# A change to a kernel

A Trainium2 kernel in Tile for eight cores. Each change is traced through the code before it is run; then its result is given, and at the end why.

## The inputs

From the reference program:

~~~python
kernel_name = 'mk_flamingo_gated_d1_seqx_r4_88210a'
~~~

The reference program's inputs, by name, type and shape, before any split over the cores:

~~~text
x: bfloat16 [4, 512, 512]
ctx_1024: bfloat16 [4, 512, 256]
g_xattn: bfloat16 [1]
g_ffn: bfloat16 [1]
L0_xattn_in_proj_w: bfloat16 [512, 256]
L0_xattn_conv_w: bfloat16 [512, 4]
L0_xattn_conv_b: bfloat16 [512]
L0_xattn_x_proj_w: bfloat16 [48, 512]
L0_xattn_dt_proj_w: bfloat16 [512, 16]
L0_xattn_dt_proj_b: bfloat16 [512]
L0_xattn_A_log: bfloat16 [512, 16]
L0_xattn_D: bfloat16 [512]
L0_ffn_gate_w: bfloat16 [8, 512]
L0_ffn_wd: bfloat16 [8, 128, 512]
L0_ffn_bd: bfloat16 [8, 128]
L0_ffn_wu: bfloat16 [8, 512, 128]
L0_ffn_bu: bfloat16 [8, 512]
L0_ffn_ws_d: bfloat16 [128, 512]
L0_ffn_bs_d: bfloat16 [128]
L0_ffn_ws_u: bfloat16 [512, 128]
L0_ffn_bs_u: bfloat16 [512]
~~~

## The kernel

This version passes the check below. Lines that stand in the diff are not repeated here, as marked.

~~~python
import concourse.bass as bass
from concourse import mybir
from concourse.masks import make_identity
from concourse.libnrt import (
    PhysicalAddress,
    get_dma_mask_from_physical,
    logical_to_physical_core_id,
    TRN2_NUM_CORES_PER_NODE as NODE,
)
from concourse.kernels.custom_comms.operand import DstId, remote_transfer
AF = mybir.ActivationFunctionType
ALU = mybir.AluOpType
f32 = mybir.dt.float32
bf = mybir.dt.bfloat16
POOL = mybir.EngineType.Pool
P = 128
L = 512
NS = 16
TC = 256
NCH = L // TC
NB = TC // P
GRP = 4
def input_shard_spec():
# ... lines 24 to 29 stand in the diff
    es = [e for e in range(16) if free >> e & 1][:want]
    assert len(es) == want
    return sum(1 << e for e in es)
def kernel(tc, ins, outs):
    nc = tc.nc
    out = outs[0]
    x, ctx = ins["x"], ins["ctx_1024"]
    V, S, G, T = nc.vector, nc.scalar, nc.gpsimd, nc.tensor
    groups = [list(range(8))]
    pid = nc.sync.partition_id()
# ... lines 40 to 122 stand in the diff
            in0=ident[:].unsqueeze(1).to_broadcast([P, 2, P]),
# ... lines 124 to 150 stand in the diff
            mv = wk.tile([P, 2], f32, name="mv", tag=tagn + "m")
            V.bn_aggr(out=mv[:], in_=st[:])
            ve = wk.tile([P, 1], f32, name="ve", tag=tagn + "e")
            V.tensor_scalar(out=ve[:], in0=mv[:, 1:2], scalar1=1e-5, scalar2=None, op0=ALU.add)
            rs = wk.tile([P, 1], f32, name="rs", tag=tagn + "r")
# ... lines 156 to 285 stand in the diff
            if True:
                for arm in tc.SwitchCoreId([POOL], n=4 * NODE):
                    me = arm.logical % 8
                    first = arm.logical - me
                    base = me - me % 2
                    tr, taken = [], 0
                    for j in range(2):
                        ph = logical_to_physical_core_id(first + base + j, arm.node_id_4, trn_type="TRN2")
                        pa = PhysicalAddress.from_phys(ph)
                        m = _engines(arm.pa.phys, ph, 8, taken)
                        taken |= m
                        tr.append(
                            remote_transfer(
                                dst_ids=[DstId(rid=pa.rid, pnc=pa.pnc)],
                                dma_engine_mask=m,
                                remote_sem=sem.sem,
                                src=yg[:, j, :],
                                dst=rx[:, (me % 2) * 256 : (me % 2 + 1) * 256],
                            )
                        )
# ... lines 306 to 360 stand in the diff
        def gather(c, fo):
            R, sem = Rs[c], cc.sems[NCH + c]
            if True:
                for arm in tc.SwitchCoreId([POOL], n=4 * NODE):
                    me = arm.logical % 8
                    first = arm.logical - me
                    ph = logical_to_physical_core_id(first, arm.node_id_4, trn_type="TRN2")
                    pa = PhysicalAddress.from_phys(ph)
                    cc.remote_dma_fused(
                        [
                            remote_transfer(
                                dst_ids=[DstId(rid=pa.rid, pnc=pa.pnc)],
                                dma_engine_mask=_engines(arm.pa.phys, ph, 8),
                                remote_sem=sem.sem,
                                src=fo[:],
                                dst=R[:, me, :],
                            )
                        ]
# ... lines 379 to 403 stand in the diff
~~~

## The check

Each version is built for the chip and then run in the instruction-level simulator with its race detector on. The run must end, and the outputs must be finite and agree with the reference within bounds. A version can fail by a data race, a semaphore race, a deadlock, NaN or inf, wrong values, a read of memory that it has not written, or a refusal by the build. The simulator fills memory that was never written with NaN and refuses most reads of bytes that still belong to an earlier tile. Tile gives a tile its slot at its first write; tiles of one tag take their slots in the order in which the code first writes them, while other ready work may be reordered; a deadlock over slots is found when the kernel is built.

## Change 1, to the kernel above

~~~diff
--- before.py
+++ after.py
@@ -24,6 +24,10 @@
     return {
         "x": (("core_a", "core_b"), None, None),
         "ctx_1024": (("core_a", "core_b"), None, None),
+        "L0_xattn_dt_proj_w": ("hbm", None),
+        "L0_xattn_dt_proj_b": ("hbm",),
+        "L0_xattn_A_log": ("hbm", None),
+        "L0_xattn_D": ("hbm",),
     }
 def _engines(src, dst, want, taken=0):
     free = get_dma_mask_from_physical(src, dst) & ~taken
@@ -40,83 +44,102 @@
     par = pid % 2
     own = par * 256
     oth = 256 - own
+    pidall = pid
+    pids = nc.scalar.partition_id()
+    pars = pids % 2
+    owns = pars * 256
+    oths = 256 - owns
     from contextlib import ExitStack
     with ExitStack() as es:
         cst = es.enter_context(tc.sbuf_pool(name="cst", bufs=1))
         wk = es.enter_context(tc.sbuf_pool(name="wk", bufs=2))
-        hp = es.enter_context(tc.sbuf_pool(name="hp", bufs=16))
-        atp = es.enter_context(tc.sbuf_pool(name="atp", bufs=24))
+        hp = es.enter_context(tc.sbuf_pool(name="hp", bufs=12))
+        atp = es.enter_context(tc.sbuf_pool(name="atp", bufs=32))
         hcp = es.enter_context(tc.sbuf_pool(name="hcp", bufs=4))
         psB = es.enter_context(tc.psum_pool(name="psB", bufs=3))
-        psY = es.enter_context(tc.psum_pool(name="psY", bufs=1))
-        psF = es.enter_context(tc.psum_pool(name="psF", bufs=4))
+        psY = es.enter_context(tc.psum_pool(name="psY", bufs=2))
+        psF = es.enter_context(tc.psum_pool(name="psF", bufs=3))
         def ftile(shape, dtype=f32):
             return psF.tile(shape, dtype, name="f", tag="f")
+        def btile(shape, dtype=f32):
+            return psB.tile(shape, dtype, name="pb", tag="pb")
+        wz = cst.tile([P, 512], bf, name="wz")
+        V.memset(wz[:], 0.0)
+        ident = cst.tile([P, P], bf, name="ident")
+        make_identity(nc, ident[:])
+        identf = cst.tile([P, P], f32, name="identf")
+        G.tensor_copy(out=identf[:], in_=ident[:])
+        mhalf = cst.tile([P, 1], f32, name="mhalf")
+        G.memset(mhalf[:], -0.5)
+        ebase = cst.tile([P, 2, NS], f32, name="ebase")
+        G.memset(ebase[:], 2.718281828459045)
+        onesf = cst.tile([P, P], f32, name="onesf")
+        G.memset(onesf[:], 1.0)
+        W = ins["L0_xattn_in_proj_w"]
+        CW = ins["L0_xattn_conv_w"]
+        CB = ins["L0_xattn_conv_b"]
+        XP = ins["L0_xattn_x_proj_w"]
         ctxT = cst.tile([P, 2, L], bf, name="ctxT")
         nc.sync.dma_start_transpose(out=ctxT[:], in_=ctx[0])
-        WT = cst.tile([P, 2, 512], bf, name="WT")
-        W = ins["L0_xattn_in_proj_w"]
-        nc.sync.dma_start_transpose(out=WT[:, :, 0:256], in_=W[bass.ds(own, 256), :])
-        nc.sync.dma_start_transpose(out=WT[:, :, 256:512], in_=W[bass.ds(oth, 256), :])
-        cw = cst.tile([P, 4, 4], bf, name="cw")
-        cb = cst.tile([P, 4], bf, name="cb")
-        CW = ins["L0_xattn_conv_w"]
-        CB = ins["L0_xattn_conv_b"]
+        WTs = []
         for i, o in enumerate((own, oth)):
-            nc.sync.dma_start(out=cw[:, 2 * i : 2 * i + 2, :], in_=CW[bass.ds(o, 256), :].rearrange("(a p) k -> p a k", p=P))
-            nc.sync.dma_start(out=cb[:, 2 * i : 2 * i + 2], in_=CB[bass.ds(o, 256)].rearrange("(a p) -> p a", p=P))
-        xpT = cst.tile([P, 4, 48], bf, name="xpT")
-        XP = ins["L0_xattn_x_proj_w"]
-        nc.sync.dma_start_transpose(out=xpT[:, 0:2, :], in_=XP[:, bass.ds(own, 256)])
-        nc.sync.dma_start_transpose(out=xpT[:, 2:4, :], in_=XP[:, bass.ds(oth, 256)])
+            w_ = cst.tile([P, 2, 256], bf, name=f"WT{i}")
+            nc.sync.dma_start_transpose(out=w_[:], in_=W[bass.ds(o, 256), :])
+            WTs.append(w_)
+        xp = cst.tile([48, 2, 256], bf, name="xp")
+        cws, cbs = [], []
+        for i, o in enumerate((owns, oths)):
+            cw = cst.tile([P, 2, 4], bf, name=f"cw{i}")
+            nc.scalar.dma_start(out=cw[:], in_=CW[bass.ds(o, 256), :].rearrange("(a p) k -> p a k", p=P))
+            cws.append(cw)
+        dtw = cst.tile([P, 2, 16], bf, name="dtw")
+        nc.scalar.dma_start(out=dtw[:], in_=ins["L0_xattn_dt_proj_w"][:].rearrange("(a p) r -> p a r", p=P))
+        for i, o in enumerate((owns, oths)):
+            nc.scalar.dma_start(out=xp[:, i, :], in_=XP[:, bass.ds(o, 256)])
+        for i, o in enumerate((owns, oths)):
+            cb = cst.tile([P, 2], bf, name=f"cb{i}")
+            nc.scalar.dma_start(out=cb[:], in_=CB[bass.ds(o, 256)].rearrange("(a p) -> p a", p=P))
+            cbs.append(cb)
+        gts = cst.tile([P, 2], bf, name="gts")
+        alog = cst.tile([P, 2, NS], bf, name="alog")
+        nc.gpsimd.dma_start(out=alog[:], in_=ins["L0_xattn_A_log"][:].rearrange("(a p) n -> p a n", p=P))
+        dtb = cst.tile([P, 2], bf, name="dtb")
+        nc.gpsimd.dma_start(out=dtb[:], in_=ins["L0_xattn_dt_proj_b"][:].rearrange("(a p) -> p a", p=P))
+        nc.gpsimd.dma_start(out=gts[:, 0:1], in_=ins["g_xattn"][:].unsqueeze(0).to_broadcast([P, 1]))
+        nc.gpsimd.dma_start(out=gts[:, 1:2], in_=ins["g_ffn"][:].unsqueeze(0).to_broadcast([P, 1]))
+        dsk = cst.tile([P, 2], bf, name="dsk")
+        nc.gpsimd.dma_start(out=dsk[:], in_=ins["L0_xattn_D"][:].rearrange("(a p) -> p a", p=P))
         xz = cst.tile([P, 2, 512], bf, name="xz")
-        nc.sync.dma_start(out=xz[:], in_=x[0, bass.ds(own, 256), :].rearrange("(a p) l -> p a l", p=P))
-        dtw = cst.tile([P, 2, 16], bf, name="dtw")
-        nc.sync.dma_start(out=dtw[:], in_=ins["L0_xattn_dt_proj_w"][bass.ds(own, 256), :].rearrange("(a p) r -> p a r", p=P))
-        dtb = cst.tile([P, 2], bf, name="dtb")
-        nc.sync.dma_start(out=dtb[:], in_=ins["L0_xattn_dt_proj_b"][bass.ds(own, 256)].rearrange("(a p) -> p a", p=P))
-        alog = cst.tile([P, 2, NS], bf, name="alog")
-        nc.sync.dma_start(out=alog[:], in_=ins["L0_xattn_A_log"][bass.ds(own, 256), :].rearrange("(a p) n -> p a n", p=P))
-        dsk = cst.tile([P, 2], bf, name="dsk")
-        nc.sync.dma_start(out=dsk[:], in_=ins["L0_xattn_D"][bass.ds(own, 256)].rearrange("(a p) -> p a", p=P))
-        gts = cst.tile([P, 2], bf, name="gts")
-        nc.scalar.dma_start(out=gts[:, 0:1], in_=ins["g_xattn"][:].unsqueeze(0).to_broadcast([P, 1]))
-        nc.scalar.dma_start(out=gts[:, 1:2], in_=ins["g_ffn"][:].unsqueeze(0).to_broadcast([P, 1]))
+        nc.scalar.dma_start(out=xz[:], in_=x[0, bass.ds(owns, 256), :].rearrange("(a p) l -> p a l", p=P))
         wdT = cst.tile([P, 4, 1152], bf, name="wdT")
+        wuT = cst.tile([P, 1, 4608], bf, name="wuT")
         nc.sync.dma_start_transpose(out=wdT[:, :, 0:1024], in_=ins["L0_ffn_wd"][:].rearrange("e b d -> (e b) d"))
         nc.sync.dma_start_transpose(out=wdT[:, :, 1024:1152], in_=ins["L0_ffn_ws_d"][:])
-        wuT = cst.tile([P, 1, 4608], bf, name="wuT")
-        nc.sync.dma_start_transpose(out=wuT[:, :, 0:4096], in_=ins["L0_ffn_wu"][:].rearrange("e d b -> (e d) b"))
-        nc.sync.dma_start_transpose(out=wuT[:, :, 4096:4608], in_=ins["L0_ffn_ws_u"][:])
-        gw = cst.tile([8, 512], bf, name="gw")
-        nc.scalar.dma_start(out=gw[:], in_=ins["L0_ffn_gate_w"][:])
-        bdr = cst.tile([1, 1152], bf, name="bdr")
-        nc.scalar.dma_start(out=bdr[:, 0:1024], in_=ins["L0_ffn_bd"][:].rearrange("e b -> (e b)").unsqueeze(0))
-        nc.scalar.dma_start(out=bdr[:, 1024:1152], in_=ins["L0_ffn_bs_d"][:].unsqueeze(0))
-        bu9 = cst.tile([9, 512], bf, name="bu9")
-        nc.scalar.dma_start(out=bu9[0:8, :], in_=ins["L0_ffn_bu"][:])
-        nc.scalar.dma_start(out=bu9[8:9, :], in_=ins["L0_ffn_bs_u"][:].unsqueeze(0))
-        xr = cst.tile([P, NCH, 512], bf, name="xr")
-        nc.sync.dma_start(
-            out=xr[:],
-            in_=x[0].rearrange("(c h t) d -> h t c d", c=NCH, h=2)[bass.ds(par, 1)].squeeze(0),
-        )
-        ident = cst.tile([P, P], bf, name="ident")
-        make_identity(nc, ident[:])
-        ones1 = cst.tile([1, P], bf, name="ones1")
-        G.memset(ones1[:], 1.0)
-        sel = cst.tile([9, 8, P], bf, name="sel")
-        G.tensor_copy(out=sel[:], in_=ident[0:9, 0:8].unsqueeze(2).to_broadcast([9, 8, P]))
-        mhalf = cst.tile([P, 1], f32, name="mhalf")
-        G.memset(mhalf[:], -0.5)
-        cdiag = cst.tile([P, 4, 4, P], bf, name="cdiag")
+        warm = psY.tile([P, 512], f32, name="py")
+        def warmup(k):
+            for _ in range(k):
+                T.matmul(warm[:], wz[:, 0:P], wz[:], start=True, stop=True)
+        warmup(14)
+        cdg = []
         for a in range(4):
-            G.tensor_tensor(
-                out=cdiag[:, a],
+            cd_ = cst.tile([P, 4, P], bf, name=f"cdg{a}")
+            eng = V if a < 2 else G
+            eng.tensor_tensor(
+                out=cd_[:],
                 in0=ident[:].unsqueeze(1).to_broadcast([P, 4, P]),
-                in1=cw[:, a, :].unsqueeze(2).to_broadcast([P, 4, P]),
+                in1=cws[a // 2][:, a % 2, :].unsqueeze(2).to_broadcast([P, 4, P]),
                 op=ALU.mult,
             )
+            cdg.append(cd_)
+        cbf = cst.tile([P, 4], f32, name="cbf")
+        for i in range(2):
+            V.tensor_copy(out=cbf[:, 2 * i : 2 * i + 2], in_=cbs[i][:])
+        dtbf = cst.tile([P, 2], f32, name="dtbf")
+        G.tensor_copy(out=dtbf[:], in_=dtb[:])
+        nA = cst.tile([P, 2, NS], f32, name="nA")
+        G.tensor_tensor(out=nA[:], in0=ebase[:], in1=alog[:], op=ALU.pow)
+        G.tensor_scalar(out=nA[:], in0=nA[:], scalar1=-1.0, scalar2=None, op0=ALU.mult)
+        tg = cst.tile([P, 2], f32, name="tg")
         ddiag = cst.tile([P, 2, P], bf, name="ddiag")
         G.tensor_tensor(
             out=ddiag[:],
@@ -124,27 +147,22 @@
             in1=dsk[:].unsqueeze(2).to_broadcast([P, 2, P]),
             op=ALU.mult,
         )
-        cbf = cst.tile([P, 4], f32, name="cbf")
-        V.tensor_copy(out=cbf[:], in_=cb[:])
-        dtbf = cst.tile([P, 2], f32, name="dtbf")
-        V.tensor_copy(out=dtbf[:], in_=dtb[:])
-        tg = cst.tile([P, 2], f32, name="tg")
-        S.activation(out=tg[:], in_=gts[:], func=AF.Tanh)
-        xs = cst.tile([P, 4, 4 + L], bf, name="xs")
-        G.memset(xs[:, :, 0:4], 0.0)
-        u = cst.tile([P, 4, L], bf, name="u")
+        dtwT = cst.tile([16, 256], bf, name="dtwT")
+        pw = ftile([16, 256], bf)
+        for a in range(2):
+            T.transpose(pw[:, a * P : (a + 1) * P], dtw[:, a, :], ident[:])
+        V.tensor_copy(out=dtwT[:], in_=pw[:])
+        xpT = cst.tile([P, 4, 48], bf, name="xpT")
+        px = ftile([P, 4, 48], bf)
         for a in range(4):
-            pp = ftile([P, L])
-            for k in range(2):
-                T.matmul(pp[:], WT[:, k, a * P : (a + 1) * P], ctxT[:, k, :], start=(k == 0), stop=(k == 1))
-            V.tensor_copy(out=xs[:, a, 4:], in_=pp[:])
-        for a in range(4):
-            pc = ftile([P, L])
-            for k in range(4):
-                T.matmul(pc[:], cdiag[:, a, k, :], xs[:, a, 1 + k : 1 + k + L], start=(k == 0), stop=(k == 3))
-            S.activation(out=u[:, a, :], in_=pc[:], func=AF.Silu, bias=cbf[:, a : a + 1])
-        sz = cst.tile([P, 2, 512], bf, name="sz")
-        szT = cst.tile([P, 4, 256], bf, name="szT")
+            T.transpose(px[:, a, :], xp[:, a // 2, (a % 2) * P : (a % 2 + 1) * P], ident[0:48, 0:48])
+        V.tensor_copy(out=xpT[:], in_=px[:])
+        WdT = cst.tile([P, 4, 256], bf, name="WdT")
+        for i in range(2):
+            pv = ftile([P, 2, 256])
+            for a in range(2):
+                T.matmul(pv[:, a, :], xp[0:16, i, a * P : (a + 1) * P], dtwT[:], start=True, stop=True)
+            S.copy(out=WdT[:, 2 * i : 2 * i + 2, :], in_=pv[:])
         def ln_stats(src, tagn):
             st = wk.tile([P, 6], f32, name="st", tag=tagn + "s")
             V.bn_stats(out=st[:], in_=src)
@@ -156,130 +174,187 @@
             G.tensor_tensor(out=rs[:], in0=ve[:], in1=mhalf[:], op=ALU.pow)
             nb = wk.tile([P, 1], f32, name="nb", tag=tagn + "n")
             V.scalar_tensor_tensor(out=nb[:], in0=mv[:, 0:1], scalar=-1.0, in1=rs[:], op0=ALU.mult, op1=ALU.mult)
-            return rs, nb
+            return rs, nb, mv
+        xs = []
+        for a in range(4):
+            xs_ = cst.tile([P, 4 + L], bf, name=f"xs{a}")
+            G.memset(xs_[:, 0:4], 0.0)
+            xs.append(xs_)
+        u = [cst.tile([P, L], bf, name=f"u{a}") for a in range(4)]
+        S.activation(out=tg[:], in_=gts[:], func=AF.Tanh)
+        def in_proj(a):
+            pp = ftile([P, L])
+            for k in range(2):
+                T.matmul(pp[:], WTs[a // 2][:, k, (a % 2) * P : (a % 2 + 1) * P], ctxT[:, k, :], start=(k == 0), stop=(k == 1))
+            V.tensor_copy(out=xs[a][:, 4:], in_=pp[:])
+        def conv(a):
+            pc = ftile([P, L])
+            for k in range(4):
+                T.matmul(pc[:], cdg[a][:, k, :], xs[a][:, 1 + k : 1 + k + L], start=(k == 0), stop=(k == 3))
+            S.activation(out=u[a][:], in_=pc[:], func=AF.Silu, bias=cbf[:, a : a + 1])
+        pd = [btile([P, L]) for _ in range(2)]
+        pC = btile([16, L])
+        def proj(k):
+            for a in range(2):
+                T.matmul(pd[a][:], WdT[:, k, a * P : (a + 1) * P], u[k][:], start=(k == 0), stop=(k == 3))
+            T.matmul(pC[:], xpT[:, k, 32:48], u[k][:], start=(k == 0), stop=(k == 3))
+        in_proj(0)
+        in_proj(1)
+        conv(0)
+        in_proj(2)
+        conv(1)
+        proj(0)
+        in_proj(3)
+        conv(2)
+        proj(1)
+        conv(3)
+        proj(2)
+        sz = cst.tile([P, 2, 512], bf, name="sz")
         for a in range(2):
-            rs, nb = ln_stats(xz[:, a, :], "z")
+            rs, nb, _ = ln_stats(xz[:, a, :], "z")
             S.activation(out=sz[:, a, :], in_=xz[:, a, :], func=AF.Silu, scale=rs[:, 0:1], bias=nb[:, 0:1])
-        dtwT = cst.tile([16, 256], bf, name="dtwT")
-        pw = ftile([16, 256], bf)
+        proj(3)
+        delta = [cst.tile([P, L], f32, name=f"delta{a}") for a in range(2)]
+        du = [cst.tile([P, L], bf, name=f"du{a}") for a in range(2)]
+        duT = [cst.tile([P, L // P, P], bf, name=f"duT{a}") for a in range(2)]
         for a in range(2):
-            T.transpose(pw[:, a * P : (a + 1) * P], dtw[:, a, :], ident[:])
-        V.tensor_copy(out=dtwT[:], in_=pw[:])
-        gwT = cst.tile([P, 4, 8], bf, name="gwT")
-        pg = ftile([P, 4, 8], bf)
-        for k in range(4):
-            T.transpose(pg[:, k, :], gw[:, k * P : (k + 1) * P], ident[0:8, 0:8])
-        V.tensor_copy(out=gwT[:], in_=pg[:])
-        nA = cst.tile([P, 2, NS], f32, name="nA")
-        aexp = cst.tile([P, 2, NS], f32, name="aexp")
-        delta = cst.tile([P, 2, L], f32, name="delta")
-        du = cst.tile([P, 2, L], bf, name="du")
-        duT = cst.tile([P, L // P, 256], bf, name="duT")
-        dgB = cst.tile([P, L // P, NS, P], bf, name="dgB")
-        Cb = cst.tile([P, NCH, NS, TC], bf, name="Cb")
-        S.activation(out=aexp[:], in_=alog[:], func=AF.Exp)
-        V.tensor_scalar(out=nA[:], in0=aexp[:], scalar1=-1.0, scalar2=None, op0=ALU.mult)
-        def front(c):
-            t0 = c * TC
-            ts = slice(t0, t0 + TC)
-            pd = ftile([48, TC])
-            for k in range(4):
-                T.matmul(pd[:], xpT[:, k, :], u[:, k, ts], start=(k == 0), stop=(k == 3))
-            dtl = wk.tile([16, TC], bf, name="dtl")
-            V.tensor_copy(out=dtl[:], in_=pd[0:16, :])
-            cs = wk.tile([48, TC], bf, name="cs")
-            V.tensor_copy(out=cs[32:48, :], in_=pd[32:48, :])
-            cd = nc.dram_tensor(f"cd{c}", [NS, TC], bf, kind="Internal")
-            nc.sync.dma_start(out=cd[:], in_=cs[32:48, :])
-            nc.sync.dma_start(out=Cb[:, c], in_=cd[:].unsqueeze(0).to_broadcast([P, NS, TC]))
-            dl = wk.tile([P, 2, TC], f32, name="dl")
-            for a in range(2):
-                pt = ftile([P, TC])
-                T.matmul(pt[:], dtwT[:, a * P : (a + 1) * P], dtl[:], start=True, stop=True)
-                ab = wk.tile([P, TC], f32, name="ab")
-                S.activation(out=ab[:], in_=pt[:], func=AF.Abs, bias=dtbf[:, a : a + 1])
-                S.activation(out=ab[:], in_=ab[:], func=AF.Exp, scale=-1.0)
-                S.activation(out=ab[:], in_=ab[:], func=AF.Ln, bias=1.0)
-                V.tensor_scalar(out=dl[:, a, :], in0=pt[:], scalar1=dtbf[:, a : a + 1], scalar2=0.0, op0=ALU.add, op1=ALU.max)
-                V.tensor_tensor(out=delta[:, a, ts], in0=dl[:, a, :], in1=ab[:], op=ALU.add)
-                V.tensor_tensor(out=du[:, a, ts], in0=delta[:, a, ts], in1=u[:, a, ts], op=ALU.mult)
-            for j in range(NB):
-                tb = c * NB + j
-                tsl = slice(tb * P, (tb + 1) * P)
-                pb = ftile([P, NS])
-                for k in range(4):
-                    T.matmul(pb[:], u[:, k, tsl], xpT[:, k, 16:32], start=(k == 0), stop=(k == 3))
-                bt = wk.tile([P, NS, 2], bf, name="bt")
-                V.tensor_copy(out=bt[:], in_=pb[:].unsqueeze(2).to_broadcast([P, NS, 2]))
-                V.tensor_tensor(
-                    out=dgB[:, tb].rearrange("p n (q r) -> p n q r", r=2),
-                    in0=ident[:].rearrange("p (q r) -> p q r", r=2).unsqueeze(1).to_broadcast([P, NS, 64, 2]),
-                    in1=bt[:].unsqueeze(2).to_broadcast([P, NS, 64, 2]),
-                    op=ALU.mult,
-                )
-                pq = ftile([P, 256], bf)
+            S.activation(out=delta[a][:], in_=pd[a][:], func=AF.Softplus, bias=dtbf[:, a : a + 1])
+        cs = cst.tile([16, L], bf, name="cs")
+        V.tensor_copy(out=cs[:], in_=pC[:])
+        cd = nc.dram_tensor("cd", [NS, L], bf, kind="Internal")
+        nc.sync.dma_start(out=cd[:], in_=cs[:])
+        Cb = [[cst.tile([P, GRP, TC], bf, name=f"Cb{c}{g}") for g in range(NS // GRP)] for c in range(NCH)]
+        def cload(c, g):
+            nc.sync.dma_start(
+                out=Cb[c][g][:],
+                in_=cd[g * GRP : (g + 1) * GRP, c * TC : (c + 1) * TC].unsqueeze(0).to_broadcast([P, GRP, TC]),
+            )
+        for g in range(NS // GRP):
+            cload(0, g)
+        bt = cst.tile([P, L // P, NS, 2], bf, name="bt")
+        pB = ftile([P, L // P, NS])
+        for tb in range(L // P):
+            for k in range(4):
+                T.matmul(pB[:, tb, :], u[k][:, tb * P : (tb + 1) * P], xpT[:, k, 16:32], start=(k == 0), stop=(k == 3))
+        V.tensor_copy(out=bt[:], in_=pB[:].unsqueeze(3).to_broadcast([P, L // P, NS, 2]))
+        dgB = [[cst.tile([P, GRP, P], bf, name=f"dgB{tb}{g}") for g in range(NS // GRP)] for tb in range(L // P)]
+        def mk_dgB(tb, g):
+            V.tensor_tensor(
+                out=dgB[tb][g][:].rearrange("p n (q r) -> p n q r", r=2),
+                in0=ident[:].rearrange("p (q r) -> p q r", r=2).unsqueeze(1).to_broadcast([P, GRP, 64, 2]),
+                in1=bt[:, tb, g * GRP : (g + 1) * GRP].unsqueeze(2).to_broadcast([P, GRP, 64, 2]),
+                op=ALU.mult,
+            )
+        for j in range(NB):
+            mk_dgB(j, 0)
+        for a in range(2):
+            V.tensor_tensor(out=du[a][:], in0=delta[a][:], in1=u[a][:], op=ALU.mult)
+            pq = ftile([P, L // P, P], bf)
+            for tb in range(L // P):
+                T.transpose(pq[:, tb, :], du[a][:, tb * P : (tb + 1) * P], ident[:])
+            (V.tensor_copy if a == 0 else S.copy)(out=duT[a][:], in_=pq[:])
+        nc.sync.dma_start_transpose(out=wuT[:, :, 0:4096], in_=ins["L0_ffn_wu"][:].rearrange("e d b -> (e d) b"))
+        nc.sync.dma_start_transpose(out=wuT[:, :, 4096:4608], in_=ins["L0_ffn_ws_u"][:])
+        for g in range(NS // GRP):
+            cload(1, g)
+        xr = cst.tile([P, NCH, 512], bf, name="xr")
+        nc.sync.dma_start(
+            out=xr[:],
+            in_=x[0].rearrange("(c h t) d -> h t c d", c=NCH, h=2)[bass.ds(par, 1)].squeeze(0),
+        )
+        gw = cst.tile([8, 512], bf, name="gw")
+        nc.gpsimd.dma_start(out=gw[:], in_=ins["L0_ffn_gate_w"][:])
+        bd9 = cst.tile([9, P], bf, name="bd9")
+        nc.gpsimd.dma_start(out=bd9[0:8, :], in_=ins["L0_ffn_bd"][:])
+        nc.gpsimd.dma_start(out=bd9[8:9, :], in_=ins["L0_ffn_bs_d"][:].unsqueeze(0))
+        bu9 = cst.tile([9, 512], bf, name="bu9")
+        nc.gpsimd.dma_start(out=bu9[0:8, :], in_=ins["L0_ffn_bu"][:])
+        nc.gpsimd.dma_start(out=bu9[8:9, :], in_=ins["L0_ffn_bs_u"][:].unsqueeze(0))
+        sel = cst.tile([9, 9, P], bf, name="sel")
+        G.tensor_copy(out=sel[:], in_=ident[0:9, 0:9].unsqueeze(2).to_broadcast([9, 9, P]))
+        szT = cst.tile([P, 4, 256], bf, name="szT")
+        gwT = cst.tile([P, 4, 8], f32, name="gwT")
+        S8 = cst.tile([P, 8], f32, name="S8")
+        def late_setup():
+            for tb in range(4):
+                pz = ftile([P, 256], bf)
                 for a in range(2):
-                    T.transpose(pq[:, a * P : (a + 1) * P], du[:, a, tsl], ident[:])
-                S.copy(out=duT[:, tb, :], in_=pq[:])
+                    T.transpose(pz[:, a * P : (a + 1) * P], sz[:, a, tb * P : (tb + 1) * P], ident[:])
+                S.activation(out=szT[:, tb, :], in_=pz[:], func=AF.Copy, scale=tg[:, 0:1])
+            pg = ftile([P, 4, 8], bf)
+            for k in range(4):
+                T.transpose(pg[:, k, :], gw[:, k * P : (k + 1) * P], ident[0:8, 0:8])
+            S.copy(out=gwT[:], in_=pg[:])
+            ps8 = ftile([P, 8])
+            for k in range(4):
+                T.matmul(ps8[:], onesf[:], gwT[:, k, :], start=(k == 0), stop=(k == 3))
+            S.copy(out=S8[:], in_=ps8[:])
         hprev = [[None] * (NS // GRP) for _ in range(2)]
-        yps = {}
-        def ssm(c):
-            t0 = c * TC
-            ts = slice(t0, t0 + TC)
+        pys = {}
+        def ssm_start(c):
             py = psY.tile([P, NB, 256], f32, name="py")
+            pys[c] = py
             for a in range(2):
                 for j in range(NB):
                     tb = c * NB + j
                     T.matmul(
                         py[:, j, a * P : (a + 1) * P],
-                        u[:, a, tb * P : (tb + 1) * P],
+                        u[a][:, tb * P : (tb + 1) * P],
                         ddiag[:, a, :],
                         start=(a == 0 and j == 0),
                         stop=False,
                     )
-                for g in range(NS // GRP):
-                    h = hp.tile([P, GRP, TC], bf, name="h")
-                    for q in range(GRP // 2):
-                        n0 = g * GRP + 2 * q
-                        pb = psB.tile([P, 2, TC], f32, name="pb")
-                        for j in range(NB):
-                            tb = c * NB + j
-                            T.matmul(
-                                pb[:, :, j * P : (j + 1) * P],
-                                duT[:, tb, a * P : (a + 1) * P],
-                                dgB[:, tb, n0 : n0 + 2, :],
-                                start=True,
-                                stop=True,
-                            )
-                        for i in range(2):
-                            n = n0 + i
-                            at = atp.tile([P, TC], f32, name="at")
-                            S.activation(out=at[:], in_=delta[:, a, ts], func=AF.Exp, scale=nA[:, a, n : n + 1])
-                            init = 0.0 if c == 0 else hprev[a][g][:, 2 * q + i, TC - 1 : TC]
-                            V.tensor_tensor_scan(
-                                out=h[:, 2 * q + i, :],
-                                data0=at[:],
-                                data1=pb[:, i, :],
-                                initial=init,
-                                op0=ALU.mult,
-                                op1=ALU.add,
-                            )
-                    hc = hcp.tile([P, GRP, TC], bf, name="hc")
-                    G.tensor_tensor(out=hc[:], in0=h[:], in1=Cb[:, c, g * GRP : (g + 1) * GRP, :], op=ALU.mult)
-                    for i in range(GRP):
-                        last = a == 1 and g == NS // GRP - 1 and i == GRP - 1
-                        for j in range(NB):
-                            T.matmul(
-                                py[:, j, a * P : (a + 1) * P],
-                                hc[:, i, j * P : (j + 1) * P],
-                                ident[:],
-                                start=False,
-                                stop=(last and j == NB - 1),
-                            )
-                    hprev[a][g] = h
+        def ssm(c, a, g):
+            py = pys[c]
+            ts = slice(c * TC, (c + 1) * TC)
+            fin = a == 1 and g == NS // GRP - 1
+            h = hp.tile([P, GRP, TC], bf, name="h")
+            hc = hcp.tile([P, GRP, TC], bf, name="hc")
+            def reduce(i0, n):
+                for i in range(i0, i0 + n):
+                    for j in range(NB):
+                        T.matmul(
+                            py[:, j, a * P : (a + 1) * P],
+                            hc[:, i, j * P : (j + 1) * P],
+                            ident[:],
+                            start=False,
+                            stop=(fin and i == GRP - 1 and j == NB - 1),
+                        )
+            for q in range(GRP // 2):
+                n0 = 2 * q
+                pb = btile([P, 2, TC])
+                for j in range(NB):
+                    tb = c * NB + j
+                    T.matmul(
+                        pb[:, :, j * P : (j + 1) * P],
+                        duT[a][:, tb, :],
+                        dgB[tb][g][:, n0 : n0 + 2, :],
+                        start=True,
+                        stop=True,
+                    )
+                for i in range(n0, n0 + 2):
+                    n = g * GRP + i
+                    at = atp.tile([P, TC], f32, name="at")
+                    S.activation(out=at[:], in_=delta[a][:, ts], func=AF.Exp, scale=nA[:, a, n : n + 1])
+                    init = 0.0 if c == 0 else hprev[a][g][:, i, TC - 1 : TC]
+                    V.tensor_tensor_scan(
+                        out=h[:, i, :],
+                        data0=at[:],
+                        data1=pb[:, i - n0, :],
+                        initial=init,
+                        op0=ALU.mult,
+                        op1=ALU.add,
+                    )
+                    if fin:
+                        V.tensor_tensor(out=hc[:, i, :], in0=h[:, i, :], in1=Cb[c][g][:, i, :], op=ALU.mult)
+                        reduce(i, 1)
+            if not fin:
+                G.tensor_tensor(out=hc[:], in0=h[:], in1=Cb[c][g][:], op=ALU.mult)
+                reduce(0, GRP)
+            hprev[a][g] = h
+        def gate_y(c):
             yg = wk.tile([P, NB, 256], bf, name="yg")
-            for j in range(NB):
-                V.tensor_tensor(out=yg[:, j, :], in0=py[:, j, :], in1=szT[:, c * NB + j, :], op=ALU.mult)
+            V.tensor_tensor(out=yg[:], in0=pys[c][:], in1=szT[:, c * NB : (c + 1) * NB, :], op=ALU.mult)
             return yg
         def exchange(c, yg):
             rx, sem = rxs[c], cc.sems[c]
@@ -306,55 +381,76 @@
                     cc.remote_dma_fused(tr)
                 cc.wait_inc(sem, 16, acquire=[rx[:]])
             return rx
-        def ffn(c, rx):
+        def ffn(c, rx, alloc):
             x2 = wk.tile([P, 512], f32, name="x2")
             V.tensor_tensor(out=x2[:], in0=xr[:, c, :], in1=rx[:], op=ALU.add)
-            rs, nb = ln_stats(x2[:], "f")
+            phs = []
+            for grp in range(3):
+                n = 4 if grp < 2 else 1
+                ph = alloc([P, n, P])
+                T.matmul(ph[:], bd9[:], sel[:, grp * 4 : grp * 4 + n, :], start=True, stop=False)
+                phs.append(ph)
+            rs, nb, mv = ln_stats(x2[:], "f")
             xn = wk.tile([P, 512], bf, name="xn")
-            S.activation(out=xn[:], in_=x2[:], func=AF.Identity, scale=rs[:, 0:1], bias=nb[:, 0:1])
+            S.activation(out=xn[:, 0:256], in_=x2[:, 0:256], func=AF.Identity, scale=rs[:, 0:1], bias=nb[:, 0:1])
+            V.tensor_scalar(out=xn[:, 256:512], in0=x2[:, 256:512], scalar1=rs[:, 0:1], scalar2=nb[:, 0:1], op0=ALU.mult, op1=ALU.add)
+            pf = ftile([P, 4, P])
+            for k in range(4):
+                T.transpose(pf[:, k, :], x2[:, k * P : (k + 1) * P], identf[:])
+            x2T = wk.tile([P, 4, P], f32, name="x2T")
+            S.copy(out=x2T[:], in_=pf[:])
             pT = ftile([P, 4, P], bf)
             for k in range(4):
                 T.transpose(pT[:, k, :], xn[:, k * P : (k + 1) * P], ident[:])
             xnT = wk.tile([P, 4, P], bf, name="xnT")
             V.tensor_copy(out=xnT[:], in_=pT[:])
+            def down(grp):
+                ph = phs[grp]
+                for i, e in enumerate(range(grp * 4, min(grp * 4 + 4, 9))):
+                    for k in range(4):
+                        T.matmul(ph[:, i, :], wdT[:, k, e * P : (e + 1) * P], xnT[:, k, :], start=False, stop=(k == 3))
+            down(0)
             plg = ftile([P, 8])
             for k in range(4):
-                T.matmul(plg[:], xnT[:, k, :], gwT[:, k, :], start=(k == 0), stop=(k == 3))
+                T.matmul(plg[:], x2T[:, k, :], gwT[:, k, :], start=(k == 0), stop=(k == 3))
+            down(1)
+            down(2)
+            nm = wk.tile([P, 1], f32, name="nm")
+            V.tensor_scalar(out=nm[:], in0=mv[:, 0:1], scalar1=-1.0, scalar2=None, op0=ALU.mult)
+            lg = wk.tile([P, 8], f32, name="lg")
+            V.scalar_tensor_tensor(out=lg[:], in0=S8[:], scalar=nm[:, 0:1], in1=plg[:], op0=ALU.mult, op1=ALU.add)
             m8 = wk.tile([P, 8], f32, name="m8")
-            V.max(out=m8[:], in_=plg[:])
+            V.max(out=m8[:], in_=lg[:])
             hb = wk.tile([P, 1], f32, name="hb")
             V.tensor_scalar(out=hb[:], in0=m8[:, 0:1], scalar1=m8[:, 1:2], scalar2=-0.5, op0=ALU.add, op1=ALU.mult)
+            lc = wk.tile([P, 8], f32, name="lc")
+            V.tensor_scalar(out=lc[:], in0=lg[:], scalar1=hb[:, 0:1], scalar2=rs[:, 0:1], op0=ALU.add, op1=ALU.mult)
             tnh = wk.tile([P, 8], f32, name="tnh")
-            S.activation(out=tnh[:], in_=plg[:], func=AF.Tanh, bias=hb[:, 0:1])
+            S.activation(out=tnh[:], in_=lc[:], func=AF.Tanh)
             V.tensor_scalar(out=tnh[:], in0=tnh[:], scalar1=1.0, scalar2=0.5, op0=ALU.add, op1=ALU.mult)
             cmb = wk.tile([P, 9], bf, name="cmb")
             G.memset(cmb[:, 8:9], 1.0)
-            V.scalar_tensor_tensor(out=cmb[:, 0:8], in0=plg[:], scalar=m8[:, 1:2], in1=tnh[:], op0=ALU.is_ge, op1=ALU.mult)
+            V.scalar_tensor_tensor(out=cmb[:, 0:8], in0=lg[:], scalar=m8[:, 1:2], in1=tnh[:], op0=ALU.is_ge, op1=ALU.mult)
             pcT = ftile([9, P], bf)
             T.transpose(pcT[:], cmb[:], ident[:])
             cT = wk.tile([9, P], bf, name="cT")
             V.tensor_copy(out=cT[:], in_=pcT[:])
-            hT = wk.tile([P, 9, P], bf, name="hT")
-            for grp in range(3):
-                es_ = range(grp * 4, min(grp * 4 + 4, 9))
-                ph = ftile([P, 4, P])
-                for i, e in enumerate(es_):
-                    for k in range(4):
-                        T.matmul(ph[:, i, :], wdT[:, k, e * P : (e + 1) * P], xnT[:, k, :], start=(k == 0), stop=False)
-                    T.matmul(ph[:, i, :], bdr[:, e * P : (e + 1) * P], ones1[:], start=False, stop=True)
+            hT = [wk.tile([P, 4 if grp < 2 else 1, P], bf, name=f"hT{grp}") for grp in range(3)]
+            pbcs = []
+            for grp in range(2):
+                pbc = ftile([P, 4, P])
+                for i in range(4):
+                    T.matmul(pbc[:, i, :], sel[:, grp * 4 + i, :], cT[:], start=True, stop=True)
+                pbcs.append(pbc)
+            for grp in (0, 1):
                 ge = wk.tile([P, 4, P], bf, name="ge")
-                if grp < 2:
-                    S.activation(out=ge[:], in_=ph[:], func=AF.Gelu)
-                    pbc = ftile([P, 4, P])
-                    for i, e in enumerate(es_):
-                        T.matmul(pbc[:, i, :], sel[:, e, :], cT[:], start=True, stop=True)
-                    V.tensor_tensor(out=hT[:, grp * 4 : grp * 4 + 4, :], in0=ge[:], in1=pbc[:], op=ALU.mult)
-                else:
-                    S.activation(out=hT[:, 8, :], in_=ph[:, 0, :], func=AF.Gelu)
+                S.activation(out=ge[:], in_=phs[grp][:], func=AF.Gelu)
+                V.tensor_tensor(out=hT[grp][:], in0=ge[:], in1=pbcs[grp][:], op=ALU.mult)
+            S.activation(out=hT[2][:], in_=phs[2][:], func=AF.Gelu)
             po = ftile([P, 512])
             T.matmul(po[:], cT[:], bu9[:], start=True, stop=False)
-            for e in range(9):
-                T.matmul(po[:], hT[:, e, :], wuT[:, 0, e * 512 : (e + 1) * 512], start=False, stop=(e == 8))
+            for e in (8, 0, 1, 2, 3, 4, 5, 6, 7):
+                T.matmul(po[:], hT[e // 4][:, e % 4, :], wuT[:, 0, e * 512 : (e + 1) * 512], start=False, stop=(e == 7))
             fo = wk.tile([P, 512], bf, name="fo")
             V.scalar_tensor_tensor(out=fo[:], in0=po[:], scalar=tg[:, 1:2], in1=x2[:], op0=ALU.mult, op1=ALU.add)
             return fo
@@ -379,25 +475,41 @@
                     )
                     if me == 0:
                         cc.wait_inc(sem, 64, acquire=[R[:]])
-            with tc.If(pid == 0):
+            with tc.If(pidall == 0):
                 ov = out.rearrange("b (c h t) d -> c h t b d", c=NCH, h=2)
                 rv = R[:].rearrange("p (b h) d -> h p b d", h=2)
                 for hh in range(2):
                     nc.sync.dma_start(out=ov[c, hh], in_=rv[hh])
-        for c in range(NCH):
-            front(c)
-        for tb in range(4):
-            pz = ftile([P, 256], bf)
-            for a in range(2):
-                T.transpose(pz[:, a * P : (a + 1) * P], sz[:, a, tb * P : (tb + 1) * P], ident[:])
-            V.tensor_scalar(out=szT[:, tb, :], in0=pz[:], scalar1=tg[:, 0:1], scalar2=None, op0=ALU.mult)
         rxs = [cst.tile([P, 512], bf, name=f"rx{c}") for c in range(NCH)]
         Rs = [cst.tile([P, 8, 512], bf, name=f"R{c}") for c in range(NCH)]
         cc = es.enter_context(
             tc.collective(replica_groups=groups, shared_outs=[t[:] for t in rxs + Rs], sems=2 * NCH)
         )
-        for c in range(NCH):
-            yg = ssm(c)
-            rx = exchange(c, yg)
-            fo = ffn(c, rx)
-            gather(c, fo)
+        NG = NS // GRP
+        order = [(a, g) for a in range(2) for g in range(NG)]
+        ssm_start(0)
+        for a, g in order:
+            ssm(0, a, g)
+            if a == 0 and g + 1 < NG:
+                for j in range(NB):
+                    mk_dgB(j, g + 1)
+            if a == 0 and g == 1:
+                late_setup()
+            if a == 1:
+                for j in range(NB):
+                    mk_dgB(NB + j, g)
+        yg = gate_y(0)
+        ssm_start(1)
+        ssm(1, 0, 0)
+        rx = exchange(0, yg)
+        ssm(1, 0, 1)
+        ssm(1, 0, 2)
+        ssm(1, 0, 3)
+        fo0 = ffn(0, rx, ftile)
+        for g in range(NG):
+            ssm(1, 1, g)
+        yg = gate_y(1)
+        rx = exchange(1, yg)
+        gather(0, fo0)
+        fo1 = ffn(1, rx, btile)
+        gather(1, fo1)
~~~

### Trace

1. The hunks in diff order.
- Shard spec: four `L0_xattn_*` inputs are split on `"hbm"`.
- Setup: scalar-side `owns`/`oths`; `hp` 16 to 12, `atp` 24 to 32, `psY` 1 to 2, `psF` 4 to 3, `psB` stays 3; loads are spread over three queues; `warm`, `cdg`, `nA` by pow, `WdT`.
- Front: `in_proj`, `conv`, `proj` with `pd[0]`, `pd[1]`, `pC` in `psB`; Softplus; one `cd` in DRAM; `Cb`, `dgB`, `duT` split into tiles; `late_setup`.
- SSM: a function per (c, a, g), with `pys`, `hprev` and a direct reduce for the last group.
- FFN: takes `alloc`; `phs` opened first with the bias; f32 transpose `pf`/`x2T`; `down`; logits corrected with `S8`.
- Tail: `pidall`, and a new order of ssm, exchange, ffn and gather.

2. Shard spec. `dtw` is `[P, 2, 16]`, 256 rows, from the whole local `dt_proj_w`; formerly `bass.ds(own, 256)` chose them with `own = par * 256`. The x axes use `core_a` and `core_b`, and `rv` unpacks the core index as `(b h)`, h=2, so the remaining axis is the pair member. The Trainium skill's architecture page has two NeuronCores sharing one HBM stack, which fits. The shard matches the old slice.

3. Banks: 3 + 2 + 3 = 8, with each tile at most 2 KiB: `pd` 512 x 4 = 2048 bytes, `py` 2 x 256 x 4 = 2048, `ph` 4 x 128 x 4 = 2048. The eight banks of the PSUM page are filled exactly.

4. SBUF. `hp` falls 16 to 12 tiles of 2 KiB (-8 KiB) and `atp` rises 24 to 32 of 1 KiB (+8 KiB). `Cb` is 8 x 2 KiB and `dgB` 16 x 1 KiB, the same bytes as before. `wz`, `identf`, `onesf`, `WdT`, `xp` and `x2T` (2 x 2 KiB) add some; `dl`, `ab`, `dtl`, `aexp` and `bdr` go. Constants are near 113 KiB, `hp`/`atp`/`hcp` 64 KiB, `wk` near 24 KiB: about 202 KiB against about 208 usable. No overflow follows from the sum.

5. Operand names. `xp` is written by two scalar DMAs and read by the `px` transposes and the `pv` matmul. `xp[0:16, i, ...]` as stationary is 16 by 128 and `dtwT` is 16 by 256, so `pv[:, a, :]` is 128 by 256. `WdT[:, 2 * i + a]` then pairs with `u[k]`, k in own-then-other order like `xpT`. `pd[a]` accumulates k=0..3 in its own bank. Each `pv` group is complete before the next start, and a start clears bits and not data, as the PSUM page states. These values agree.

6. `AF.Softplus`: is it available? The ScalarE page gives an open list of functions, and the Trainium skill does not name Softplus. Nothing printed shows a refusal; some doubt remains. `nA` uses `ALU.pow` on GpSimd with SBUF operands only, the operation `ln_stats` already issues there; G reads `alog`, `ident`, `cws`, all SBUF.

7. Front PSUM slots. `pd[0]`, `pd[1]`, `pC` take the three `psB` slots. Their releases need `proj(3)`, Softplus and the `cs` copy, none of which needs another `psB` tile. `in_proj` and `conv` use `psF` tiles that each drain on their own. `warm` holds one `py` slot until its 14 matmuls end. No cycle.

8. SSM slots. `hp` has 12 slots. Chunk 0 writes h0..h7 and `hprev` keeps all eight; chunk 1 writes h8 reading h0, up to h11 reading h3; h12 needs h0's slot, whose last reader is the scan of h8. That holds. The two `py` tiles of chunks 0 and 1 fit two slots: `warm` ends before chunk 1 begins. `pb` is read by two scans and then freed.

9. `late_setup` runs after `ssm(0, 0, 1)`: `pz`, `pg`, `ps8` are each copied out and released. `gw` was loaded and `onesf` set to 1.0; `S8[p, e]` becomes the column sum of the gate weights, used in `lg = S8 * (-mean) + plg`. `szT` is written before `gate_y(0)`. Fine.

10. FFN on chunk 0: `fo0 = ffn(0, rx, ftile)`. The suspicion: how many tiles of tag `f` are alive at once? `alloc` is `ftile`, `psF.tile(shape, dtype, name="f", tag="f")`, with `bufs=3`.
- grp 0: `ph = alloc([P, n, P])`, first write `T.matmul(ph[:], bd9[:], sel[:, grp * 4 : grp * 4 + n, :], start=True, stop=False)`: slot 1.
- grp 1: slot 2.
- grp 2 (n=1, padded to a bank): slot 3.
- Next: `pf = ftile([P, 4, P])`, first write `T.transpose(pf[:, k, :], x2[...], identf[:])`: a fourth tile of the same tag.

11. Can one of the three be released before `pf` is written? The last reader of `phs[0]` is `S.activation(out=ge[:], in_=phs[grp][:], func=AF.Gelu)`. Before it `down(0)` must write `ph[:, i, :]` with `start=False`, using `xnT`. `xnT` is copied from `pT = ftile([P, 4, P], bf)`, the fifth tile of the tag, written after `pf`. First writes of one tag keep code order, so `pT` cannot overtake `pf`; even if it could, it too would find no slot. `phs[1]` and `phs[2]` have the same dependence through `down(1)`, `down(2)`.
The cycle: `pf` waits for a release of `phs[0..2]`; each release waits for Gelu; Gelu waits for `down`; `down` waits for `xnT`; `xnT` waits for `pT`; `pT` waits behind `pf` for a slot.

12. Could other ready work free a slot? Earlier `f` tiles (`pz`, `pg`, `ps8`, `pq` among them) are all finished and already outside the count: three slots in total, all three held by `phs`. Reordering of other engines' work does not add a slot. The bias matmuls do not depend on `x2`, but issuing them early or late leaves the order of the tag's first writes the same. No line closes this suspicion.

13. The second call, `ffn(1, rx, btile)`, puts `phs` in `psB`'s three slots, where the scans' `pb` tiles are done by then, leaving `psF` for `pf`, `pT`, `plg`, `pcT`, two `pbc` and `po`. At most two `pbc` are live with `pcT` drained, so that call has no cycle. The fault is in chunk 0 only.

14. Remaining numerics. The bias matmul gives `bd9[4*grp+i, p]` through `sel`, `down` adds four k products in the same bank, and no other start falls in that bank. `e in (8, 0, ..., 7)` indexes `hT[2][:, 0, :]` first and stops at e=7. These are consistent.

15. Remaining order. `exchange(1)` precedes `gather(0)`; semaphores are `cc.sems[c]` and `cc.sems[NCH + c]`, distinct per use. The body of the fused transfer is unchanged. No further finding.

16. Weighing. The slot cycle in `ffn(0, rx, ftile)` is independent of timing and is found while the kernel is built, before any simulated value, race or NaN can occur. The only rival is a refusal over `AF.Softplus`, which no printed line supports. The forecast is a deadlock over the three `psF` slots.

Verdict before the run: it deadlocks (chance of passing: 4 in 100).

### Result

The version deadlocked.

~~~text
concourse.bass_interp.DeadlockException: Deadlock detected!
Tile f_1359 (needed by I-1360, InstMatmult from kernel.py::399) is waiting for a slot of tag 'f' (without tag= or offset=, a tile's tag is its name) of pool 'psF' (bufs=3); all of that tag's slots are held by f_1340, f_1342, f_1344.
If the tiles on a line above must be live at the same time, raise bufs= for their tag or give some of them another tag.
Core 0, ins I-1361, InstMatmult from kernel.py::399 deadlocked waiting for instruction I-1360, InstMatmult from kernel.py::399 to start in instruction I-1361
Core 0, ins I-1362, InstMatmult from kernel.py::399 deadlocked waiting for instruction I-1361, InstMatmult from kernel.py::399 to start in instruction I-1362
Core 0, ins I-1365, InstTensorCopy from kernel.py::401 deadlocked waiting for instruction I-1363, InstMatmult from kernel.py::399 to complete in instruction I-1365
Core 0, ins I-1365, InstTensorCopy from kernel.py::401 deadlocked waiting for instruction I-1360, InstMatmult from kernel.py::399 to complete in instruction I-1365
Core 0, ins I-1365, InstTensorCopy from kernel.py::401 deadlocked waiting for instruction I-1361, InstMatmult 
~~~

## Trying a fix

Steps 10 and 11 found it: `f_1359` is `pf`, first written at line 399, and `f_1340`, `f_1342` and `f_1344` are the three `phs` tiles of `ffn(0, rx, ftile)`, filling `psF` (`bufs=3`). Taking `phs` from `psB`, as `ffn(1, rx, btile)` does, breaks the cycle within eight banks.

~~~diff
--- before.py
+++ after.py
@@ -506,5 +506,5 @@
         ssm(1, 0, 2)
         ssm(1, 0, 3)
-        fo0 = ffn(0, rx, ftile)
+        fo0 = ffn(0, rx, btile)
         for g in range(NG):
             ssm(1, 1, g)
~~~

The three `phs` tiles take `psB` slots after the `pb` tiles of `ssm(1, 0, 3)`, whose scans need nothing from the FFN. `pf`, `pT` and `plg` then find `psF` free, Gelu releases `phs`, and `ssm(1, 1, g)` follows in `psB`. Banks stay at 3 + 2 + 3. The remaining risk is a fault that the build stop hid: Softplus, the "hbm" shards or the numerics. None is shown by the printed lines, so a pass is likelier. Chance of passing: 80 in 100.

The patched version stopped with an error in the simulator.

~~~text
concourse.bass_interp.WorkerFailure: Worker process crashed during simulation: 5 (exit code 1), 6 (exit code 1)
Worker 5 raised RuntimeError: I-1377: start=False matmul into pb_1340 outside an open accumulation group in that PSUM bank (none started, already stopped, or the data belongs to another group): missing start=True?
(The other workers' errors are in this exception's `raised`, and on stderr.)
~~~

### A second try, on top of the first

The slot deadlock is gone; it hid a second fault. Worker 5 now stops at I-1377, a `start=False` matmul into `pb_1340`, the name that `f_1340`, `phs[0]`, carries in `psB`; the other workers' errors are not printed. The bias matmul opens one group over the whole tile with `start=True, stop=False`. In `down`, `stop=(k == 3)` closes it after the fourth product of `i` = 0. Counting on from I-1365, I-1377 is likely `i` = 1, `k` = 0, which finds the group already stopped. Change 1 introduced this stop beside the shared bias start. A repair is one stop, at the last product of each tile: `e` is 3, 7 or 8, and `k` is 3. A start per `i` would discard the bias. The single line serves `down(0)`, `down(1)` and `down(2)` in both chunks.

~~~diff
--- before.py
+++ after.py
@@ -409,5 +409,5 @@
                 for i, e in enumerate(range(grp * 4, min(grp * 4 + 4, 9))):
                     for k in range(4):
-                        T.matmul(ph[:, i, :], wdT[:, k, e * P : (e + 1) * P], xnT[:, k, :], start=False, stop=(k == 3))
+                        T.matmul(ph[:, i, :], wdT[:, k, e * P : (e + 1) * P], xnT[:, k, :], start=False, stop=(k == 3 and e == min(grp * 4 + 3, 8)))
             down(0)
             plg = ftile([P, 8])
~~~

Each `phs` tile now has one start, at the bias, and one stop, at its sixteenth product, or its fourth for `grp` 2. No other start falls in its bank. This is the form `py` already uses over its four regions. Slots and space totals do not move. The front and the first scans ran on worker 5 without a reported error, which eases the doubt over Softplus; the corrected logits, the final values, `exchange(1)` and the gathers remain untested. Chance of passing: 84 in 100.

The patched version passed the check.

The run confirms the two patches together; the patched version was not run on a chip. The first patch cures the slot deadlock, and gives up room in `psB`: the `pb` tiles of `ssm(1, 1, g)` queue behind `phs`. Opening `phs` later inside `ffn` was another place. The second patch only quiets the check, since the Trainium skill's PSUM page gives `last_mm` no observable effect. The first forecast's "None is shown by the printed lines" is false: `stop=(k == 3)` was printed.

## Why change 1 failed

The rule that decides the deadlock is the check's own: tiles of one tag are first written in code order, and a slot comes back only after its tile's last use. Before the change, `psF` had four slots, and each `ph` was opened after `xnT` and read within its own turn of the loop.

The second fault has another rule: for matmuls written as here, on the same partitions, the simulator lets a `start=False` matmul write only into an accumulation group that is open in its bank, and a stop closes that group, whichever columns the stopping matmul writes. One bias start over the whole tile therefore allows one stop, at the tile's last product. Before the change, each `i` had its own start at `k == 0` and its own stop at its bias matmul. In hardware the written-bits decide whether a matmul adds or overwrites, and the last-matmul flag leaves them alone.

On a chip. The build stops while the instructions are being ordered, so no program exists and nothing reaches a chip.

The trace in hindsight. Steps 10 to 12 decided the deadlock: three `phs` tiles fill `psF`, and the release chain through `pT` closes the cycle. Step 11 takes `pf` as the blocked tile, and the message bears it out. Step 13 finds no slot cycle in the `btile` call; the patched version makes both calls that way and builds. Its "The fault is in chunk 0 only" holds for the slot cycle alone: the early stop stood in `down`, which both calls run.

Step 14 missed the second fault: it looked for another start in the bank and found none, but not for a stop that came too early, and its "These are consistent" does not hold for the check. Step 16 is wrong with it: "The only rival" was not the refusal over `AF.Softplus`. The doubt of step 6 over that function is settled for the check, since the patched version leaves it in place. Step 4's total was an estimate, and no result contradicts it.

To carry over. When accumulators are opened earlier in a function, find the tiles of that tag that must be first written before their last reader can run, add the most of these that are live at once to the open accumulators, and compare the sum with `bufs`, separately for each pool the caller passes in. When one start comes to cover several regions of a bank on the same partitions, look at the stops too: for the simulator, with matmuls written as here, one may stand, on the last matmul of the whole tile.
